# Expert-weight staging, zero source for the sorted rows, and Pool/ACT ordering before the mixer

A Trainium2 kernel in raw Bass, reviewed for correctness before it was run.

## The reference

~~~python
import numpy as np
import jax
import jax.numpy as jnp
def _softmax(x, axis=-1):
    return jax.nn.softmax(x, axis=axis)
def _gelu(x):
    return jax.nn.gelu(x, approximate=True)
def _silu(x):
    return jax.nn.silu(x)
def _sigmoid(x):
    return jax.nn.sigmoid(x)
def _layernorm(x, axis=-1, eps=1e-05):
    m = jnp.mean(x, axis=axis, keepdims=True)
    v = jnp.var(x, axis=axis, keepdims=True)
    return (x - m) / jnp.sqrt(v + eps)
def _scatter_add(tgt, idx, src, axis=0):
    return tgt.at[idx].add(src)
def _segment_sum(src, seg, n):
    return jax.ops.segment_sum(src, seg, n)
kernel_name = 'mk_recurrent_d1_jaxref_r8_bebc3c'
def setup_inputs(seed: int=0):
    np.random.seed(seed)
    _w = jnp.asarray
    def _L0_attn_setup():
        import jax, jax.numpy as jnp
        import numpy as np
        B, T, D, DF, K = (4, 256, 128, 2, 7)
        H = D * DF
        def _causal_dwconv(v, w, b):
            lhs = v.transpose(0, 2, 1)
            rhs = w[:, None, :]
            y = jax.lax.conv_general_dilated(lhs, rhs, window_strides=(1,), padding=[(w.shape[-1] - 1, 0)], dimension_numbers=('NCH', 'OIH', 'NCH'), feature_group_count=w.shape[0])
            return y.transpose(0, 2, 1) + b
        def _ssm(v, log_decay, mix_w, mix_b):
            decay = jax.nn.sigmoid(log_decay)
            a = jnp.broadcast_to(decay, v.shape)
            def comb(c1, c2):
                a1, b1 = c1
                a2, b2 = c2
                return (a1 * a2, b1 * a2 + b2)
            _, y = jax.lax.associative_scan(comb, (a, v), axis=1)
            return y @ mix_w + mix_b
        key = jax.random.key(seed)
        ks = jax.random.split(key, 8)
        sc = 0.02
        return {'x': jax.random.normal(ks[0], (B, T, D), jnp.float32), 'norm_gamma': jnp.ones((D,), jnp.float32), 'norm_beta': jnp.zeros((D,), jnp.float32), 'in_w': jax.random.normal(ks[1], (D, 2 * H), jnp.float32) * sc, 'in_b': jnp.zeros((2 * H,), jnp.float32), 'dw_w': jax.random.normal(ks[2], (H, K), jnp.float32) * sc, 'dw_b': jnp.zeros((H,), jnp.float32), 'log_decay': jax.random.normal(ks[3], (H,), jnp.float32), 'mix_w': jax.random.normal(ks[4], (H, H), jnp.float32) * sc, 'mix_b': jnp.zeros((H,), jnp.float32), 'out_w': jax.random.normal(ks[5], (H, D), jnp.float32) * sc, 'out_b': jnp.zeros((D,), jnp.float32)}
    _L0_attn_in = _L0_attn_setup()
    def _L0_ffn_setup():
        import jax, jax.numpy as jnp
        import numpy as np
        D_MODEL = 128
        HIDDEN = 512
        NUM_EXPERTS = 8
        TOP_K = 2
        DEPTH = 12
        DEPTH_SCALE = 1.0 / np.sqrt(DEPTH)
        key = jax.random.key(seed)
        k_x, k_r, k_g, k_u, k_d = jax.random.split(key, 5)
        s_in = 1.0 / np.sqrt(D_MODEL)
        s_hid = 1.0 / np.sqrt(HIDDEN)
        return {'x': jax.random.normal(k_x, (2, 256, D_MODEL), dtype=jnp.float32), 'Wr': jax.random.normal(k_r, (D_MODEL, NUM_EXPERTS), dtype=jnp.float32) * s_in, 'Wg': jax.random.normal(k_g, (NUM_EXPERTS, D_MODEL, HIDDEN), dtype=jnp.float32) * s_in, 'Wu': jax.random.normal(k_u, (NUM_EXPERTS, D_MODEL, HIDDEN), dtype=jnp.float32) * s_in, 'Wd': jax.random.normal(k_d, (NUM_EXPERTS, HIDDEN, D_MODEL), dtype=jnp.float32) * s_hid}
    _L0_ffn_in = _L0_ffn_setup()
    _d = {'L0_attn_x': _L0_attn_in['x'], 'L0_attn_norm_gamma': _L0_attn_in['norm_gamma'], 'L0_attn_norm_beta': _L0_attn_in['norm_beta'], 'L0_attn_in_w': _L0_attn_in['in_w'], 'L0_attn_in_b': _L0_attn_in['in_b'], 'L0_attn_dw_w': _L0_attn_in['dw_w'], 'L0_attn_dw_b': _L0_attn_in['dw_b'], 'L0_attn_log_decay': _L0_attn_in['log_decay'], 'L0_attn_mix_w': _L0_attn_in['mix_w'], 'L0_attn_mix_b': _L0_attn_in['mix_b'], 'L0_attn_out_w': _L0_attn_in['out_w'], 'L0_attn_out_b': _L0_attn_in['out_b'], 'L0_ffn_Wr': _L0_ffn_in['Wr'], 'L0_ffn_Wg': _L0_ffn_in['Wg'], 'L0_ffn_Wu': _L0_ffn_in['Wu'], 'L0_ffn_Wd': _L0_ffn_in['Wd']}
    _x0 = _d['L0_attn_x']
    _d['L0_attn_x'] = jax.random.normal(jax.random.fold_in(jax.random.key(seed), 1), (16, 512, 128), dtype=_x0.dtype)
    del _x0
    return _d
def reference(L0_attn_x, L0_attn_norm_gamma, L0_attn_norm_beta, L0_attn_in_w, L0_attn_in_b, L0_attn_dw_w, L0_attn_dw_b, L0_attn_log_decay, L0_attn_mix_w, L0_attn_mix_b, L0_attn_out_w, L0_attn_out_b, L0_ffn_Wr, L0_ffn_Wg, L0_ffn_Wu, L0_ffn_Wd):
    def _L0_attn_ref(x, norm_gamma, norm_beta, in_w, in_b, dw_w, dw_b, log_decay, mix_w, mix_b, out_w, out_b):
        import jax, jax.numpy as jnp
        import numpy as np
        B, T, D, DF, K = (4, 256, 128, 2, 7)
        H = D * DF
        def _causal_dwconv(v, w, b):
            lhs = v.transpose(0, 2, 1)
            rhs = w[:, None, :]
            y = jax.lax.conv_general_dilated(lhs, rhs, window_strides=(1,), padding=[(w.shape[-1] - 1, 0)], dimension_numbers=('NCH', 'OIH', 'NCH'), feature_group_count=w.shape[0])
            return y.transpose(0, 2, 1) + b
        def _ssm(v, log_decay, mix_w, mix_b):
            decay = jax.nn.sigmoid(log_decay)
            a = jnp.broadcast_to(decay, v.shape)
            def comb(c1, c2):
                a1, b1 = c1
                a2, b2 = c2
                return (a1 * a2, b1 * a2 + b2)
            _, y = jax.lax.associative_scan(comb, (a, v), axis=1)
            return y @ mix_w + mix_b
        res = x
        mu = x.mean(-1, keepdims=True)
        var = x.var(-1, keepdims=True)
        xn = (x - mu) * jax.lax.rsqrt(var + 1e-05) * norm_gamma + norm_beta
        u = xn @ in_w + in_b
        g, v = jnp.split(u, 2, axis=-1)
        g = jax.nn.sigmoid(g)
        v = _causal_dwconv(v, dw_w, dw_b) + _ssm(v, log_decay, mix_w, mix_b)
        y = g * v @ out_w + out_b
        return res + y
    def _L0_ffn_ref(x, Wr, Wg, Wu, Wd):
        import jax, jax.numpy as jnp
        import numpy as np
        D_MODEL = 128
        HIDDEN = 512
        NUM_EXPERTS = 8
        TOP_K = 2
        DEPTH = 12
        DEPTH_SCALE = 1.0 / np.sqrt(DEPTH)
        B, T, C = x.shape
        flat_x = x.reshape(-1, C)
        logits = flat_x @ Wr
        top_vals, top_idx = jax.lax.top_k(logits, TOP_K)
        rw = jax.nn.softmax(top_vals.astype(jnp.float32), axis=-1).astype(x.dtype)
        combine = jnp.sum(rw[..., None] * jax.nn.one_hot(top_idx, NUM_EXPERTS, dtype=x.dtype), axis=1)
        g = jnp.einsum('nc,ech->neh', flat_x, Wg)
        u = jnp.einsum('nc,ech->neh', flat_x, Wu)
        h = jax.nn.silu(g) * u
        eo = jnp.einsum('neh,ehc->nec', h, Wd) * DEPTH_SCALE
        out = jnp.einsum('ne,nec->nc', combine, eo)
        return out.reshape(B, T, C)
    x = L0_attn_x
    xn = _layernorm(x, axis=-1)
    s = _L0_attn_ref(xn, L0_attn_norm_gamma, L0_attn_norm_beta, L0_attn_in_w, L0_attn_in_b, L0_attn_dw_w, L0_attn_dw_b, L0_attn_log_decay, L0_attn_mix_w, L0_attn_mix_b, L0_attn_out_w, L0_attn_out_b)
    g = _silu(_L0_ffn_ref(xn, L0_ffn_Wr, L0_ffn_Wg, L0_ffn_Wu, L0_ffn_Wd))
    x = x + s * g
    return x
_drawn_inputs = setup_inputs
def setup_inputs(seed=0):
    import zlib
    import numpy as np
    out = dict(_drawn_inputs(seed))
    spreads = {'L0_attn_norm_gamma': (1.0, 0.6),
     'L0_attn_norm_beta': (0.0, 0.8),
     'L0_attn_in_b': (0.0, 0.8),
     'L0_attn_dw_b': (0.0, 2.0),
     'L0_attn_mix_b': (0.0, 2.0),
     'L0_attn_out_b': (0.0, 2.0)}
    factors = {'L0_attn_in_w': 8.0,
     'L0_attn_dw_w': 171.409,
     'L0_attn_log_decay': 8.0,
     'L0_attn_mix_w': 8.0,
     'L0_attn_out_w': 8.0}
    for name, (base, spread) in spreads.items():
        noise = np.random.default_rng([zlib.crc32(name.encode()), seed]).standard_normal(out[name].shape)
        drawn = base * np.exp(spread * noise) if base else spread * noise
        out[name] = jnp.asarray(drawn.astype(out[name].dtype))
    for name, factor in factors.items():
        out[name] = (out[name] * factor).astype(out[name].dtype)
    return out
~~~

## The kernel before

This version failed with a data race:

~~~text
RaceCondition: Single-core race (core 0)
READ(work) without proper synchronization with prior op WRITE(work) which is Activation instruction #81, but this READ is only synchronized with Activation instructions through #54.
Prior Instruction I-1461 : ACT Activation wait:S[g_product]>=1 out=[dt.float32@work_set:[[3072, 128], [1, 512]]] in=[dt.float32@bank3_set:[[512, 128], [1, 512]], dt.float32@params_set+6:[[64, 128], [1, 1]], 1, 0] func=ActivationFunctionType.Sigmoid  update:S[gate_ready]++1
Current Instruction I-564 :  PL TensorTensor wait:S[expert_hi]>=14 out=[dt.float32r@gu_w_set+13312:[[16384, 128], [1, 1024]]] in=[dt.float32@work_set:[[3072, 128], [1, 1024]], dt.float32@gu_w_set+12288:[[16384, 128], [1, 1024]]] op=AluOpType.subtract  update:S[expert_lo]++1
~~~

Parts that the change does not touch are left out, as marked.

~~~python
import concourse.bass as bass
from concourse import mybir
from contextlib import ExitStack
def recurrent_moe_block(nc, x, gamma, beta, in_w, in_b, dw_w, dw_b, log_decay, mix_w, mix_b,
                        out_w, out_b, w_route, w_gate, w_up, w_down, out):
    F32, F32R, I32, U32 = mybir.dt.float32, mybir.dt.float32r, mybir.dt.int32, mybir.dt.uint32
    ALU, ACT, AX = mybir.AluOpType, mybir.ActivationFunctionType, mybir.AxisListType
    P = 128
    B, T, D = x.shape
    H = in_w.shape[1] // 2
    K = dw_w.shape[1]
    E, _, HID = w_gate.shape
    TOPK = 2
    PAD = K - 1
    CB = H // P
    HB = HID // P
    S = T // P
    NS = B * S
    GROUPS = 2
    BG, SG = B // GROUPS, NS // GROUPS
    QT = 4
    NT = -(-(SG * TOPK + E - 1) // 8) * 8
    NQ = NT // QT
    TILES = GROUPS * NT
    EPS = 1e-5
    DEPTH_SCALE = 1.0 / (12 ** 0.5)
    HEAD = 5
    RING = 4
    x_v = x.rearrange("b (j p) d -> b p j d", p=P)
    out_v = out.rearrange("b (j p) d -> b p j d", p=P)
    sorted_x = nc.dram_tensor("sorted_x", [TILES * P, D], F32, kind="Internal").ap()
    sorted_y = nc.dram_tensor("sorted_y", [TILES * P, D], F32, kind="Internal").ap()
# ... lines 33 to 35 left out
    with ctx:
        def sb(name, shape, dt=F32):
            return ctx.enter_context(nc.sbuf_tensor(name, shape, dt))
        def sem(name):
            return ctx.enter_context(nc.semaphore(name))
        xn = sb("xn", [P, NS * D])
        gu_w = sb("gu_w", [P, E * 2 * 2 * HID], F32R)
        dn_w = sb("dn_w", [P, E * 2 * HB * D], F32R)
        inw = sb("inw", [P, 2, 2 * H], F32R)
        mixw = sb("mixw", [P, 2, CB, H], F32R)
# ... lines 46 to 63 left out
        outb_f = sb("outb_f", [1, D])
        work = sb("work", [P, 6 * HID])
        stage = work[:, :].rearrange("p (r n) -> p r n", r=2)
        silu_h = work[:, 0:2 * HID].rearrange("p (r n) -> p r n", r=2)
        x_quad = work[:, 2 * HID:4 * HID].rearrange("p (r n) -> p r n", r=2)
        y_quad = work[:, 4 * HID:6 * HID].rearrange("p (r n) -> p r n", r=2)
        gate = work[:, 0:2 * HID].rearrange("p (c t) -> p c t", c=CB)
        xhl = sb("xhl", [P, 2, 2, P], F32R)
        hhl = sb("hhl", [P, 2, 2, HID], F32R)
        zhl = sb("zhl", [P, 2, T], F32R)
        vpad = sb("vpad", [P, CB, PAD + T])
# ... lines 75 to 86 left out
        def scratch(*shape):
# ... lines 88 to 91 left out
            at[0] += n
            assert at[0] <= RING * S * TOPK * D
            return v if len(shape) == 1 else v.rearrange("p (a b) -> p a b", a=shape[0])
        inw_raw, mixw_raw, outw_raw = scratch(2 * H), scratch(CB * H), scratch(CB * D)
        tri_f = scratch(2 * P)
# ... lines 97 to 110 left out
        banks = [ctx.enter_context(nc.psum_tensor(f"bank{k}", [P, 512], F32)) for k in range(8)]
# ... lines 112 to 117 left out
        s_zero = sem("zeros_built")
        s_zeroed = sem("sorted_x_zeroed")
        s_w = [sem("expert_loaded_0"), sem("expert_loaded_1")]
        s_whi = sem("expert_hi")
        s_wlo = sem("expert_lo")
        s_n = sem("norm_steps")
        s_var = sem("variance_ready")
        s_std = sem("std_ready")
        s_xnr = sem("xn_ready")
        s_xnc = sem("xn_kept")
        s_xt = sem("xn_transposed")
        s_xte = sem("xn_t_ready")
        s_lg = sem("logits_summed")
# ... lines 131 to 170 left out
        s_yh = sem("state_hi")
        s_yl = sem("state_lo")
        s_mx = sem("mix_product")
        s_gv = sem("gated_sum")
        s_gvh = sem("gated_hi")
        s_gvl = sem("gated_lo")
        s_o = sem("out_product")
        s_s = sem("s_ready")
        s_gt = [sem("gather_even"), sem("gather_odd")]
        s_gtb = sem("batches_gathered")
        s_xb = sem("x_back_loaded")
        s_f = sem("combine_steps")
        s_fc = sem("ffn_combined")
        s_fsi = sem("ffn_silu")
        s_fin = sem("result_ready")
        s_out = sem("result_stored")
        block = ctx.enter_context(nc.Block())
        class Linked:
            def __init__(self, engine, counter):
                self.engine, self.counter, self.base, self.n = engine, counter, 0, 0
            def __call__(self, instruction, wait=True):
                self.n += 1
                instruction.then_inc(self.counter, 1)
                if wait:
                    self.engine.wait_ge(self.counter, self.base + self.n)
        XW = 2 * S
        NORM_STEPS = B // 2
        GW = SG * E
        def experts_schedule(first, step, last):
            for k in range(8):
                step(k, k, True)
            with first(1, TILES // 8 - 1) as it:
                for k in range(8):
                    step(it * 8 + k, k, False)
            for k in range(8):
                step(TILES - 8 + k, k, True)
            for k in range(last):
                step(TILES + k, k, True)
        @block.sync
        def _(sp):
            def load_x(step_, par):
                for h in range(2):
                    sp.dma_start(x_in[par].rearrange("p (h j d) -> p h j d", h=2, d=D)[:, h],
                                 x_v[bass.ds(2 * step_ + h, 1)].rearrange("a p j d -> (a p) j d")
                                 ).then_inc(s_x[par], 16)
            load_x(0, 0)
            for dst, src in ((route_w[:, :], w_route),
                             (gamma_c, gamma.rearrange("(p a) -> p a", a=1)),
                             (beta_c, beta.rearrange("(p a) -> p a", a=1)),
                             (inb_c, in_b.rearrange("(c p) -> p c", p=P)),
                             (dww_c.rearrange("p (c k) -> p c k", c=CB),
                              dw_w.rearrange("(c p) k -> p c k", p=P)),
                             (dwb_c, dw_b.rearrange("(c p) -> p c", p=P)),
                             (mixb_c, mix_b.rearrange("(c p) -> p c", p=P)),
                             (ld_c, log_decay.rearrange("(c p) -> p c", p=P)),
                             (outb_f[:, :], out_b.rearrange("(a d) -> a d", a=1))):
                with nc.allow_non_contiguous_dma(reason="a few small parameters"):
                    sp.dma_start(dst, src).then_inc(s_params, 16)
            sp.dma_start(inw_raw, in_w).then_inc(s_mixraw, 16)
            sp.dma_start(mixw_raw.rearrange("p (c n) -> p c n", c=CB),
                         mix_w.rearrange("(c p) n -> p c n", p=P)).then_inc(s_mixraw, 16)
            sp.dma_start(outw_raw.rearrange("p (c n) -> p c n", c=CB),
                         out_w.rearrange("(c p) n -> p c n", p=P)).then_inc(s_mixraw, 16)
            load_x(1, 1)
            sp.wait_ge(s_zero, 1)
            zeros = dn_w[:, (E - 1) * 2 * HID:(E - 1) * 2 * HID + HID].bitcast(F32)
            for half in range(2):
                sp.dma_start(sx_v[half * GROUPS * NQ // 2:(half + 1) * GROUPS * NQ // 2]
                             .rearrange("q p n -> p q n"),
                             zeros.rearrange("p (a n) -> p a n", a=1)
                             .to_broadcast([P, GROUPS * NQ // 2, HID])).then_inc(s_zeroed, 16)
            with sp.Fori(1, NORM_STEPS // 2) as it:
                for par in range(2):
                    sp.wait_ge(s_xnc, 2 * it + par - 1)
                    sp.wait_ge(s_xt, 2 * (2 * it + par - 1))
                    load_x(2 * it + par, par)
            def quad_in(q, slot, reuse):
                if reuse:
                    sp.wait_ge(s_fx, (q - 1) * QT)
                sp.dma_start(x_quad[:, slot, :], sx_v[bass.ds(q, 1)].rearrange("a p n -> (a p) n")
                             ).then_inc(s_q[slot], 16)
            def quad_out(q, slot):
                sp.wait_ge(s_fye, (q + 1) * QT)
                sp.dma_start(sy_v[bass.ds(q, 1)].rearrange("a p n -> (a p) n"), y_quad[:, slot, :]
                             ).then_inc(s_yst[slot], 16)
            sp.wait_ge(s_wlo, 2 * E)
            sp.wait_ge(s_scb, BG)
            quad_in(0, 0, False)
            quad_in(1, 1, False)
            with sp.Fori(1, NQ // 2) as it:
                for slot in range(2):
                    quad_in(2 * it + slot, slot, True)
                    quad_out(2 * it + slot - 2, slot)
            sp.wait_ge(s_scb, 2 * BG)
            with sp.Fori(NQ // 2, NQ) as it:
                for slot in range(2):
                    quad_in(2 * it + slot, slot, True)
                    quad_out(2 * it + slot - 2, slot)
            for slot in range(2):
                quad_out(GROUPS * NQ - 2 + slot, slot)
            def batch_in(b):
                sp.dma_start(x_back.rearrange("p (j d) -> p j d", d=D),
                             x_v[bass.ds(b, 1)].rearrange("a p j d -> (a p) j d")
                             ).then_inc(s_xb, 16)
            def batch_out(b):
                sp.wait_ge(s_fin, b + 1)
                sp.dma_start(out_v[bass.ds(b, 1)].rearrange("a p j d -> (a p) j d"),
                             x_back.rearrange("p (j d) -> p j d", d=D)).then_inc(s_out, 16)
            batch_in(0)
            with sp.Fori(1, B) as b:
                batch_out(b - 1)
                sp.wait_ge(s_out, 16 * b)
                batch_in(b)
            batch_out(B - 1)
            sp.wait_ge(s_out, 16 * B)
        @block.gpsimd
        def _(pool):
            nc.gpsimd.memset(dn_w[:, (E - 1) * 2 * HID:(E - 1) * 2 * HID + HID].bitcast(F32), 0.0
                             ).then_inc(s_zero, 1)
            nc.gpsimd.memset(ident[:, :], 0.0).then_inc(s_const, 1)
            nc.gpsimd.memset(tri_f, 1.0).then_inc(s_tri, 1)
            pool.wait_ge(s_const, 1)
            nc.gpsimd.affine_select(out=ident[:, :], in_=ident[:, :], compare_op=ALU.not_equal,
                                    fill=1.0, base=0, pattern=[[-1, P]], channel_multiplier=1
                                    ).then_inc(s_const, 1)
            pool.wait_ge(s_tri, 1)
            nc.gpsimd.affine_select(out=tri_f[:, 0:P], in_=tri_f[:, 0:P], compare_op=ALU.is_ge,
                                    fill=0.0, base=-1, pattern=[[1, P]], channel_multiplier=-1
                                    ).then_inc(s_tri, 1)
            def load_expert(e, par):
                pool.dma_start(stage[:, par, 0:HID],
                               w_gate[bass.ds(e, 1)].rearrange("a p n -> (a p) n")
                               ).then_inc(s_w[par], 16)
                pool.dma_start(stage[:, par, HID:2 * HID],
                               w_up[bass.ds(e, 1)].rearrange("a p n -> (a p) n")
                               ).then_inc(s_w[par], 16)
                pool.dma_start(stage[:, par, 2 * HID:3 * HID].rearrange("p (h c) -> p h c", c=D),
                               w_down[bass.ds(e, 1)].rearrange("a (h p) c -> (a p) h c", p=P)
                               ).then_inc(s_w[par], 16)
            def split_expert(e, par):
                pool.wait_ge(s_whi, 2 * (e + 1))
                hi = gu_w[:, bass.ds(e * 4 * HID, 2 * HID)].bitcast(F32)
                lo = gu_w[:, bass.ds(e * 4 * HID + 2 * HID, 2 * HID)]
                nc.gpsimd.tensor_tensor(out=lo, in0=stage[:, par, 0:2 * HID], in1=hi,
                                        op=ALU.subtract).then_inc(s_wlo, 1)
                hi = dn_w[:, bass.ds(e * 2 * HID, HID)].bitcast(F32)
                lo = dn_w[:, bass.ds(e * 2 * HID + HID, HID)]
                nc.gpsimd.tensor_tensor(out=lo, in0=stage[:, par, 2 * HID:3 * HID], in1=hi,
                                        op=ALU.subtract).then_inc(s_wlo, 1)
            load_expert(0, 0)
            load_expert(1, 1)
            with pool.Fori(0, E // 2 - 1) as it:
                for par in range(2):
                    split_expert(2 * it + par, par)
                    pool.wait_ge(s_wlo, 2 * (2 * it + par + 1))
                    load_expert(2 * it + par + 2, par)
            def scatter(g):
                pool.wait_ge(s_place, g + 1)
                pool.wait_ge(s_xnc, (g + 1) * NORM_STEPS // GROUPS)
                if g == 0:
                    pool.wait_ge(s_zeroed, 32)
                for b in range(g * BG, (g + 1) * BG):
                    for t in range(b * S, (b + 1) * S):
                        for k in range(TOPK):
                            pool.indirect_dma_start(
                                sorted_x, bass.IndirectOffsetOnAxis(ap=rows[:, k, t:t + 1], axis=0),
                                xn[:, t * D:(t + 1) * D], None).then_inc(s_sc[b % 2], 16)
                    if b > g * BG:
                        confirm(s_sc, s_scb, b - 1)
                confirm(s_sc, s_scb, (g + 1) * BG - 1)
            def confirm(landed, batches, b):
                pool.wait_ge(landed[b % 2], 16 * TOPK * S * (b // 2 + 1))
                pool.sem_inc(batches, 1)
            scatter(0)
            for par in range(2):
                split_expert(E - 2 + par, par)
            scatter(1)
            for b in range(B):
                if b % BG == 0:
                    for slot in range(2):
                        pool.wait_ge(s_yst[slot], 16 * (b // BG + 1) * NQ // 2)
                if b == 0:
                    pool.wait_ge(s_mw, 1)
                if b >= RING:
                    pool.wait_ge(s_fin, b - RING + 1)
                for j in range(S):
                    for k in range(TOPK):
                        t, slot = b * S + j, ((b % RING) * S + j) * TOPK + k
                        pool.indirect_dma_start(
                            ga[:, slot * D:(slot + 1) * D], None, sorted_y,
                            bass.IndirectOffsetOnAxis(ap=rows[:, k, t:t + 1], axis=0)
                        ).then_inc(s_gt[b % 2], 16)
                if b >= 1:
                    confirm(s_gt, s_gtb, b - 1)
            confirm(s_gt, s_gtb, B - 1)
        @block.scalar
        def _(act):
            def norm_step(s, par, first):
                act.wait_ge(s_var, s + 1)
                act.activation(std, var_eps, ACT.Sqrt).then_inc(s_std, 1)
                act.wait_ge(s_w[par], 48 * ((s - par) // 2 + 1) if isinstance(s, int)
                            else 24 * (s - par) + 48)
                act.activation(gu_w[:, bass.ds(s * 4 * HID, 2 * HID)], stage[:, par, 0:2 * HID],
                               ACT.Copy).then_inc(s_whi, 1)
                act.activation(dn_w[:, bass.ds(s * 2 * HID, HID)], stage[:, par, 2 * HID:3 * HID],
                               ACT.Copy).then_inc(s_whi, 1)
                act.wait_ge(s_xnr, s + 1)
                act.activation(xn[:, bass.ds(s * XW * D, XW * D)], x_in[par], ACT.Copy
                               ).then_inc(s_xnc, 1)
                for h in range(2):
                    act.wait_ge(s_xt, 2 * s + h + 1)
                    if not first:
                        act.wait_ge(s_lg, 2 * s + h - 1)
                    act.activation(xn_t[h], banks[h][:, :], ACT.Copy).then_inc(s_xte, 1)
                for h in range(2):
                    act.wait_ge(s_lg, 2 * s + h + 1)
                    act.activation(logits[:, bass.ds((2 * s + h) * S * E, S * E)],
                                   banks[2 + h][:, 0:S * E], ACT.Copy).then_inc(s_lge, 1)
            def route(g):
                act.wait_ge(s_gap, g + 1)
                for k, sign in enumerate((1.0, -1.0)):
                    act.activation(rw[:, k, g * SG:(g + 1) * SG], gap, ACT.Sigmoid, scale=sign
                                   ).then_inc(s_sig, 1)
                act.wait_ge(s_nv, g + 1)
                act.activation(max1, var_n[:, g * SG:(g + 1) * SG], ACT.Sqrt).then_inc(s_nsd, 1)
            norm_step(0, 0, True)
            norm_step(1, 1, False)
            with act.Fori(1, NORM_STEPS // 4) as it:
                for par in range(2):
                    norm_step(2 * it + par, par, False)
            route(0)
            act.wait_ge(s_zeroed, 32)
            with act.Fori(NORM_STEPS // 4, NORM_STEPS // 2) as it:
                for par in range(2):
                    norm_step(2 * it + par, par, False)
            route(1)
            act.wait_ge(s_params, 16 * 9)
            act.activation(decay_c, ld_c, ACT.Sigmoid).then_inc(s_dec, 1)
            def make_z(b, first):
                if first:
                    act.wait_ge(s_xnc, NORM_STEPS)
                    act.wait_ge(s_xt, 2 * NORM_STEPS)
                    act.wait_ge(s_mw, 1)
                else:
                    act.wait_ge(s_zt, b)
                for j in range(S):
                    last = act.activation(z[:, j * D:(j + 1) * D],
                                          xn[:, bass.ds((b * S + j) * D, D)], ACT.Copy,
                                          scale=var_n[:, bass.ds(b * S + j, 1)])
                last.then_inc(s_z, 1)
                act.wait_ge(s_zt, b + 1)
                if not first:
                    act.wait_ge(s_g, 2 * b)
                act.activation(zhl[:, 0, :], banks[0][:, :], ACT.Copy).then_inc(s_zh, 1)
            def v_out(b, c, first):
                act.wait_ge(s_v, 2 * b + c + 1)
                if not first:
                    act.wait_ge(s_yl, 2 * b + c - 1)
                act.activation(vpad[:, c, PAD:PAD + T], banks[1 + c][:, :], ACT.Identity,
                               bias=bias_c[:, CB + c:CB + c + 1]).then_inc(s_ve, 1)
            def tap_and_gate(b, first):
                for c in range(CB):
                    act.wait_ge(s_ve, 2 * b + c + 1)
                    if not first:
                        act.wait_ge(s_gvl, 2 * b + c - 1)
                    act.activation(acc[:, c * T:(c + 1) * T], vpad[:, c, 0:T], ACT.Identity,
                                   scale=dww_c[:, c * K:c * K + 1], bias=addb_c[:, c:c + 1]
                                   ).then_inc(s_t0, 1)
                for c in range(CB):
                    act.wait_ge(s_g, 2 * b + c + 1)
                    act.activation(gate[:, c, :], banks[3 + c][:, :], ACT.Sigmoid,
                                   bias=bias_c[:, c:c + 1]).then_inc(s_ge, 1)
            def mixer_a(b, first):
                make_z(b, first)
                for c in range(CB):
                    v_out(b, c, first)
                tap_and_gate(b, first)
            def mixer_b(b, more, with_final):
                if more:
                    make_z(b + 1, False)
                for c in range(CB):
                    act.wait_ge(s_y, 2 * b + c + 1)
                    if not (isinstance(b, int) and b == 0):
                        act.wait_ge(s_o, b)
                    act.activation(chl[:, 0, c, :], vpad[:, c, PAD:PAD + T], ACT.Copy
                                   ).then_inc(s_yh, 1)
                if more:
                    for c in range(CB):
                        v_out(b + 1, c, False)
                act.wait_ge(s_mx, 2 * b + 2)
                for c in range(CB):
                    act.wait_ge(s_gv, 2 * b + c + 1)
                    act.activation(chl[:, 0, c, :], acc[:, c * T:(c + 1) * T], ACT.Copy
                                   ).then_inc(s_gvh, 1)
                if with_final:
                    final(b - HEAD)
                if more:
                    tap_and_gate(b + 1, False)
            def final(b):
                act.wait_ge(s_fc, b + 1)
                v = ga[:, bass.ds((b % RING) * S * TOPK * D, S * TOPK * D)] \
                    .rearrange("p (j k d) -> p j k d", j=S, k=TOPK)[:, :, 0, :]
                act.activation(v, v, ACT.Silu).then_inc(s_fsi, 1)
            mixer_a(0, True)
            mixer_b(0, True, False)
            with act.Fori(1, HEAD - 1) as b:
                mixer_b(b, True, False)
            mixer_b(HEAD - 1, False, False)
            def expert_step(i, k, ends):
                nxt, prev, old = i + 1, i - 1, i - 2
                if not ends or nxt < TILES:
                    x_hi(nxt, (k + 1) % 2, ends)
                if not ends or i < TILES:
                    act.wait_ge(s_fg, i + 1)
                    if not ends or i >= 2:
                        act.wait_ge(s_ft, i - 1)
                    act.activation(silu_h[:, k % 2, :], banks[1 + k % 2][:, :], ACT.Silu
                                   ).then_inc(s_fs, 1)
                if not ends or 0 <= prev < TILES:
                    act.wait_ge(s_ft, prev + 1)
                    if not ends or prev >= 2:
                        act.wait_ge(s_fy, prev - 1)
                    act.activation(hhl[:, (k - 1) % 2, 0, :], banks[5 + (k - 1) % 2][:, :], ACT.Copy
                                   ).then_inc(s_fhh, 1)
                if not ends or 0 <= old < TILES:
                    slot, sub = ((k - 2) // QT) % 2, (k - 2) % QT
                    act.wait_ge(s_fy, old + 1)
                    if sub == 0 and (not ends or old >= 2 * QT):
                        act.wait_ge(s_yst[slot], 16 * (old // (2 * QT)) if ends
                                    else 2 * (old - 4 * slot))
                    act.activation(y_quad[:, slot, sub * D:(sub + 1) * D], banks[7][:, 0:D],
                                   ACT.Copy).then_inc(s_fye, 1)
            def x_hi(i, par, ends):
                act.wait_ge(s_fx, i + 1)
                if not ends or i >= 2:
                    act.wait_ge(s_fu, i - 1)
                act.activation(xhl[:, par, 0, :], banks[0][:, 0:P], ACT.Copy).then_inc(s_fxh, 1)
            act.wait_ge(s_gv, 2 * HEAD)
            x_hi(0, 0, True)
# ... lines 510 to 521 left out
        def _(dve):
            V = nc.vector
# ... lines 524 to 533 left out
            NORM_LINKS = 12
            def norm_step(s, par):
                norm.base, norm.n = s * NORM_LINKS, 0
                xs = x_in[par]
                dve.wait_ge(s_x[par], 32 * ((s - par) // 2 + 1) if isinstance(s, int)
                            else 16 * (s - par) + 32)
                for j in range(XW):
                    last = V.bn_stats(stats[:, j, :], xs[:, j * D:(j + 1) * D])
# ... lines 542 to 568 left out
                norm(V.tensor_tensor(out=newton, in0=rstd, in1=rstd, op=ALU.mult))
                norm(V.tensor_tensor(out=var_n[:, bass.ds(s * XW, XW)], in0=newton,
                                     in1=var, op=ALU.mult))
                assert norm.n == NORM_LINKS
            link = Linked(dve, s_r)
            def by_tile(a, n=E):
# ... lines 575 to 583 left out
            def route(g):
# ... lines 585 to 661 left out
                link(V.tensor_tensor(out=v, in0=max2, in1=gap, op=ALU.mult))
            half = NORM_STEPS // 4
            for g in range(GROUPS):
                with dve.Fori(g * half, (g + 1) * half) as it:
                    for par in range(2):
                        norm_step(2 * it + par, par)
                route(g)
            link = Linked(dve, s_prep)
# ... lines 670 to 683 left out
            link(V.tensor_copy(outb[:, 2, :], ones_f[0:1, :].to_broadcast([1, D])))
            dve.wait_ge(s_lg, 2 * NORM_STEPS)
            link(V.memset(vpad[:, :, 0:PAD], 0.0))
            dve.sem_inc(s_mw, 1)
            steps = Linked(dve, s_c)
            MIXER_LINKS = CB * (K - 1) + 2 * CB
            def z_lo(b, first):
                dve.wait_ge(s_zh, b + 1)
                if not first:
                    dve.wait_ge(s_g, 2 * b)
                V.tensor_tensor(out=zhl[:, 1, :], in0=banks[0][:, :], in1=zhl[:, 0, :].bitcast(F32),
# ... lines 695 to 711 left out
            def s_out(b):
                dve.wait_ge(s_o, b + 1)
                dve.wait_ge(s_scb, b + 1)
                v = xn[:, bass.ds(b * S * D, S * D)]
                V.tensor_tensor(out=v, in0=v, in1=banks[7][:, :], op=ALU.add).then_inc(s_s, 1)
            def mixer_b(b, more, with_final):
# ... lines 718 to 735 left out
                for c in range(CB):
                    split(b, c, acc[:, c * T:(c + 1) * T], s_gvh, s_gvl)
                assert steps.n == MIXER_LINKS
                if with_final:
                    finish(b - HEAD)
                s_out(b)
            combine_steps = Linked(dve, s_f)
            def combine(b):
                combine_steps.base, combine_steps.n = b * 2, 0
                dve.wait_ge(s_gtb, b + 1)
                v = ga[:, bass.ds((b % RING) * S * TOPK * D, S * TOPK * D)] \
                    .rearrange("p (j k d) -> p j k d", j=S, k=TOPK)
                for j in range(S):
                    last = V.tensor_scalar(out=v[:, j, 0, :], in0=v[:, j, 0, :],
                                           scalar1=rw[:, 0, bass.ds(b * S + j, 1)], scalar2=None,
                                           op0=ALU.mult)
                combine_steps(last)
                for j in range(S):
                    last = V.scalar_tensor_tensor(out=v[:, j, 0, :], in0=v[:, j, 1, :],
                                                  scalar=rw[:, 1, bass.ds(b * S + j, 1)],
                                                  in1=v[:, j, 0, :], op0=ALU.mult, op1=ALU.add)
                last.then_inc(s_fc, 1)
            def finish(b):
                combine_steps.base, combine_steps.n = b * 2 + 1, 0
                dve.wait_ge(s_fsi, b + 1)
                dve.wait_ge(s_s, b + 1)
                v = ga[:, bass.ds((b % RING) * S * TOPK * D, S * TOPK * D)] \
                    .rearrange("p (j k d) -> p j k d", j=S, k=TOPK)[:, :, 0, :]
                s_b = xn[:, bass.ds(b * S * D, S * D)].rearrange("p (j d) -> p j d", d=D)
                combine_steps(V.tensor_tensor(out=v, in0=v, in1=s_b, op=ALU.mult))
                dve.wait_ge(s_xb, 16 * (b + 1))
# ... lines 767 to 779 left out
            def expert_step(i, k, ends):
# ... lines 781 to 788 left out
                if not ends or 0 <= i - 1 < TILES:
                    par = (k - 1) % 2
                    dve.wait_ge(s_fhh, i)
                    V.tensor_tensor(out=hhl[:, par, 1, :], in0=banks[5 + par][:, :],
                                    in1=hhl[:, par, 0, :].bitcast(F32), op=ALU.subtract
                                    ).then_inc(s_fhl, 1)
            x_lo(0, 0)
# ... lines 796 to 804 left out
        def _(pe):
            mm = nc.tensor.matmul
            def three(out_ps, stat, mov, start, stop):
                mm(out_ps, stat[0], mov[0], start=start, stop=False)
                mm(out_ps, stat[0], mov[1], start=False, stop=False)
                return mm(out_ps, stat[1], mov[0], start=False, stop=stop)
            def norm_step(s, par, first):
                pe.wait_ge(s_xnr, s + 1)
                for h in range(2):
                    if not first:
                        pe.wait_ge(s_xte, 2 * s + h - 1)
                    for j in range(S):
                        t = h * S + j
                        last = nc.tensor.transpose(banks[h][:, j * P:(j + 1) * P],
                                                   x_in[par][:, t * D:(t + 1) * D], ident[:, :])
                    last.then_inc(s_xt, 1)
                for h in range(2):
                    pe.wait_ge(s_xte, 2 * s + h + 1)
                    if not first:
                        pe.wait_ge(s_lge, 2 * s + h - 1)
                    for j in range(S):
# ... lines 826 to 836 left out
            pe.wait_ge(s_tri, 4)
            norm_step(0, 0, True)
            norm_step(1, 1, False)
            with pe.Fori(1, NORM_STEPS // 4) as it:
                for par in range(2):
                    norm_step(2 * it + par, par, False)
            count(0)
            with pe.Fori(NORM_STEPS // 4, NORM_STEPS // 2) as it:
                for par in range(2):
                    norm_step(2 * it + par, par, False)
            count(1)
            pe.wait_ge(s_mixraw, 48)
# ... lines 849 to 851 left out
            last.then_inc(s_bmm, 1)
            def z_turn(b, first):
                pe.wait_ge(s_z, b + 1)
                if first:
                    pe.wait_ge(s_mw, 1)
                else:
                    pe.wait_ge(s_zl, b)
                for j in range(S):
                    last = nc.tensor.transpose(banks[0][:, j * P:(j + 1) * P],
                                               z[:, j * D:(j + 1) * D], ident[:, :])
                last.then_inc(s_zt, 1)
            def project(b, first):
                pe.wait_ge(s_zl, b + 1)
                for kind, done, emptied, bank in ((1, s_v, s_ve, 1), (0, s_g, s_ge, 3)):
                    for c in range(CB):
                        if not first:
                            pe.wait_ge(emptied, 2 * b + c - 1)
                        n = (kind * CB + c) * P
                        three(banks[bank + c][:, :], [inw[:, l, n:n + P] for l in range(2)],
                              [zhl[:, l, :] for l in range(2)], True, True).then_inc(done, 1)
            def mixer_b(b, more, with_final):
# ... lines 873 to 876 left out
                for m in range(CB):
# ... lines 878 to 881 left out
                    last.then_inc(s_mx, 1)
                if not (isinstance(b, int) and b == 0):
                    pe.wait_ge(s_s, b)
                pe.wait_ge(s_gvl, 2 * b + 2)
# ... lines 886 to 899 left out
            def x_turn(i, k, ends):
                slot, sub = (k // QT) % 2, k % QT
                if sub == 0:
                    pe.wait_ge(s_q[slot], 16 * (i // (2 * QT) + 1) if ends
                               else 2 * (i - 4 * slot) + 16)
                if not ends or i >= 1:
                    pe.wait_ge(s_fxl, i)
                nc.tensor.transpose(banks[0][:, 0:P], x_quad[:, slot, sub * P:(sub + 1) * P],
                                    ident[:, :]).then_inc(s_fx, 1)
            def expert_step(i, k, ends):
                if k == 0:
                    experts.clear()
                    for n in range(-2 if not ends or i >= 2 else 0, 8 if not ends or i < TILES else 0):
                        experts[n] = pe.value_load(tile_expert[0:1, bass.ds(i + n, 1)],
                                                   min_val=0, max_val=E - 1)
                if not ends or i + 1 < TILES:
                    x_turn(i + 1, (k + 1) % 8, ends)
                if not ends or i < TILES:
                    w = experts[k] * (4 * HID)
                    pe.wait_ge(s_fxl, i + 1)
                    for half, done, emptied in ((0, s_fg, s_fs), (1, s_fu, s_fh)):
                        if not ends or i >= 2:
                            pe.wait_ge(emptied, i - 1)
                        three(banks[1 + 2 * half + k % 2][:, :],
                              [xhl[:, k % 2, l, :] for l in range(2)],
                              [gu_w[:, bass.ds(w + l * 2 * HID + half * HID, HID)]
                               for l in range(2)], True, True).then_inc(done, 1)
                if not ends or 0 <= i - 1 < TILES:
# ... lines 928 to 935 left out
                if not ends or 0 <= i - 2 < TILES:
                    par = k % 2
                    w = experts[k - 2] * (2 * HID)
                    pe.wait_ge(s_fhl, i - 1)
                    if not ends or i - 2 >= 1:
                        pe.wait_ge(s_fye, i - 2)
                    for n in range(HB):
                        last = three(banks[7][:, 0:D],
                                     [hhl[:, par, l, n * P:(n + 1) * P] for l in range(2)],
                                     [dn_w[:, bass.ds(w + l * HID + n * D, D)] for l in range(2)],
                                     n == 0, n == HB - 1)
                    last.then_inc(s_fy, 1)
            experts = {}
            pe.wait_ge(s_wlo, 2 * E)
            pe.wait_ge(s_s, HEAD)
            x_turn(0, 0, True)
# ... lines 952 to 958 left out
_INS = ['L0_attn_x', 'L0_attn_norm_gamma', 'L0_attn_norm_beta', 'L0_attn_in_w', 'L0_attn_in_b',
        'L0_attn_dw_w', 'L0_attn_dw_b', 'L0_attn_log_decay', 'L0_attn_mix_w', 'L0_attn_mix_b',
        'L0_attn_out_w', 'L0_attn_out_b', 'L0_ffn_Wr', 'L0_ffn_Wg', 'L0_ffn_Wu', 'L0_ffn_Wd']
def kernel(**inputs):
# ... lines 963 to 968 left out
    for name in _INS:
        a = _np.ascontiguousarray(inputs[name])
        arrays[f"in_{name}_dram"] = a
        args.append(nc.dram_tensor(f"in_{name}_dram", a.shape, _mybir.dt.from_np(a.dtype),
                                   kind="ExternalInput").ap())
    shape = arrays["in_L0_attn_x_dram"].shape
    args.append(nc.dram_tensor("out_dram", shape, _mybir.dt.float32, kind="ExternalOutput").ap())
# ... lines 976 to 979 left out
~~~

## The change

The staging buffer for expert weights shares `work` with the mixer's `gate`, so all eight experts should be split before the first gate is written. ACT now converts two experts in each of the first four norm steps. Pool splits the last pair before the first scatter, and ACT waits for all sixteen splits before its first gate write. The zero source for `sorted_x` moves from the last expert's slot in `dn_w` to `hhl`, so converting expert 7 no longer has to wait for the zeroing DMAs. SP also computes one wait target ahead of its waits with `snap`.

~~~diff
--- before.py
+++ after.py
@@ -232,18 +232,19 @@
             sp.dma_start(outw_raw.rearrange("p (c n) -> p c n", c=CB),
                          out_w.rearrange("(c p) n -> p c n", p=P)).then_inc(s_mixraw, 16)
             load_x(1, 1)
             sp.wait_ge(s_zero, 1)
-            zeros = dn_w[:, (E - 1) * 2 * HID:(E - 1) * 2 * HID + HID].bitcast(F32)
+            zeros = hhl[:, 0, 0, :].bitcast(F32)
             for half in range(2):
                 sp.dma_start(sx_v[half * GROUPS * NQ // 2:(half + 1) * GROUPS * NQ // 2]
                              .rearrange("q p n -> p q n"),
                              zeros.rearrange("p (a n) -> p a n", a=1)
                              .to_broadcast([P, GROUPS * NQ // 2, HID])).then_inc(s_zeroed, 16)
             with sp.Fori(1, NORM_STEPS // 2) as it:
                 for par in range(2):
+                    transposed = sp.snap(4 * it + 2 * par - 2)
                     sp.wait_ge(s_xnc, 2 * it + par - 1)
-                    sp.wait_ge(s_xt, 2 * (2 * it + par - 1))
+                    sp.wait_ge(s_xt, transposed)
                     load_x(2 * it + par, par)
             def quad_in(q, slot, reuse):
                 if reuse:
                     sp.wait_ge(s_fx, (q - 1) * QT)
@@ -284,9 +285,9 @@
             batch_out(B - 1)
             sp.wait_ge(s_out, 16 * B)
         @block.gpsimd
         def _(pool):
-            nc.gpsimd.memset(dn_w[:, (E - 1) * 2 * HID:(E - 1) * 2 * HID + HID].bitcast(F32), 0.0
+            nc.gpsimd.memset(hhl[:, 0, 0, :].bitcast(F32), 0.0
                              ).then_inc(s_zero, 1)
             nc.gpsimd.memset(ident[:, :], 0.0).then_inc(s_const, 1)
             nc.gpsimd.memset(tri_f, 1.0).then_inc(s_tri, 1)
             pool.wait_ge(s_const, 1)
@@ -340,11 +341,11 @@
                 confirm(s_sc, s_scb, (g + 1) * BG - 1)
             def confirm(landed, batches, b):
                 pool.wait_ge(landed[b % 2], 16 * TOPK * S * (b // 2 + 1))
                 pool.sem_inc(batches, 1)
-            scatter(0)
             for par in range(2):
                 split_expert(E - 2 + par, par)
+            scatter(0)
             scatter(1)
             for b in range(B):
                 if b % BG == 0:
                     for slot in range(2):
@@ -364,17 +365,17 @@
                     confirm(s_gt, s_gtb, b - 1)
             confirm(s_gt, s_gtb, B - 1)
         @block.scalar
         def _(act):
-            def norm_step(s, par, first):
+            def norm_step(s, par, first, with_experts=False):
                 act.wait_ge(s_var, s + 1)
                 act.activation(std, var_eps, ACT.Sqrt).then_inc(s_std, 1)
-                act.wait_ge(s_w[par], 48 * ((s - par) // 2 + 1) if isinstance(s, int)
-                            else 24 * (s - par) + 48)
-                act.activation(gu_w[:, bass.ds(s * 4 * HID, 2 * HID)], stage[:, par, 0:2 * HID],
-                               ACT.Copy).then_inc(s_whi, 1)
-                act.activation(dn_w[:, bass.ds(s * 2 * HID, HID)], stage[:, par, 2 * HID:3 * HID],
-                               ACT.Copy).then_inc(s_whi, 1)
+                for n in range(2 if with_experts else 0):
+                    act.wait_ge(s_w[n], 48 * (s + 1))
+                    act.activation(gu_w[:, bass.ds((2 * s + n) * 4 * HID, 2 * HID)],
+                                   stage[:, n, 0:2 * HID], ACT.Copy).then_inc(s_whi, 1)
+                    act.activation(dn_w[:, bass.ds((2 * s + n) * 2 * HID, HID)],
+                                   stage[:, n, 2 * HID:3 * HID], ACT.Copy).then_inc(s_whi, 1)
                 act.wait_ge(s_xnr, s + 1)
                 act.activation(xn[:, bass.ds(s * XW * D, XW * D)], x_in[par], ACT.Copy
                                ).then_inc(s_xnc, 1)
                 for h in range(2):
@@ -392,15 +393,15 @@
                     act.activation(rw[:, k, g * SG:(g + 1) * SG], gap, ACT.Sigmoid, scale=sign
                                    ).then_inc(s_sig, 1)
                 act.wait_ge(s_nv, g + 1)
                 act.activation(max1, var_n[:, g * SG:(g + 1) * SG], ACT.Sqrt).then_inc(s_nsd, 1)
-            norm_step(0, 0, True)
-            norm_step(1, 1, False)
+            norm_step(0, 0, True, True)
+            norm_step(1, 1, False, True)
             with act.Fori(1, NORM_STEPS // 4) as it:
                 for par in range(2):
-                    norm_step(2 * it + par, par, False)
+                    norm_step(2 * it + par, par, False, True)
+            assert NORM_STEPS // GROUPS * 2 == E
             route(0)
-            act.wait_ge(s_zeroed, 32)
             with act.Fori(NORM_STEPS // 4, NORM_STEPS // 2) as it:
                 for par in range(2):
                     norm_step(2 * it + par, par, False)
             route(1)
@@ -435,8 +436,10 @@
                         act.wait_ge(s_gvl, 2 * b + c - 1)
                     act.activation(acc[:, c * T:(c + 1) * T], vpad[:, c, 0:T], ACT.Identity,
                                    scale=dww_c[:, c * K:c * K + 1], bias=addb_c[:, c:c + 1]
                                    ).then_inc(s_t0, 1)
+                if first:
+                    act.wait_ge(s_wlo, 2 * E)
                 for c in range(CB):
                     act.wait_ge(s_g, 2 * b + c + 1)
                     act.activation(gate[:, c, :], banks[3 + c][:, :], ACT.Sigmoid,
                                    bias=bias_c[:, c:c + 1]).then_inc(s_ge, 1)
~~~

## The check

The check is the build for the chip, then a run in the instruction-level simulator with its race detector on. The run must end, and the outputs must be finite and agree with the reference within bounds. The ways it can end:

A. it passes
B. a data race: two accesses to the same memory (SBUF, PSUM or DRAM) that nothing orders, a PSUM bank conflict among them
C. a semaphore race: a wait that different increments can meet, or an increment or clear that is not ordered with a wait and can change what the wait sees
D. deadlock or hang: instructions wait on each other for ever, whether the build finds the cycle, the simulator stops, or the run times out
E. NaN or inf turns up in an output or on the way
F. wrong values: finite, but they differ from the reference by more than the check allows
G. a read of memory that was never written or still holds another tile's data, or an access out of bounds
H. the build refuses the kernel: no space, an operand or instruction that the hardware rules do not allow, or a check of the builder such as low-precision accumulation
I. the chip stops the program with an error

## The review, before the run

Sizes: B=16, S=4, E=8, HID=512, NORM_STEPS=8, GROUPS=2, NQ=18, TILES=144.

**The reported race (`stage` against `gate`).** `gate` is `work[:, 0:1024]`; stage half 0 is columns 0–1535. Pool's last stage reads are the splits of experts 6 and 7. Each split increments `s_wlo` twice, so eight experts give 16. ACT now runs `act.wait_ge(s_wlo, 2 * E)` before its first Sigmoid into `gate`. The wait is under `if first`, but ACT runs in order, so later writes inherit it. SP's first `x_quad` load already waits for the same count. Closed.

**Expert counts.** Step s converts experts 2s and 2s+1. Each half receives 48 per load, and `act.wait_ge(s_w[n], 48 * (s + 1))` asks for 48, 96, 144 and 192. Four loads per half give exactly 192. The next load into a half needs this step's `s_whi`, so no later increment can satisfy the wait early. The ACT loop `Fori(1, NORM_STEPS // 4)` has one trip, s=2 and 3. The largest index is expert 7, within `gu_w` and `dn_w`. `s_whi` rises by 4 per step to 16, and Pool's last wait is 16.

**Stage reuse.** `load_expert(e+2)` follows `split_expert(e)`, which waits for ACT's reads through `s_whi`, and then Pool waits for its own split through `s_wlo`. Safe.

**Deadlock.** ACT step s needs loads whose only ACT dependency is step s-1. Pool's splits of 6 and 7 need ACT step 3 only. `scatter(0)` then needs `s_place`, four `s_xnc` increments and `s_zeroed`, none of which waits on the gate. DVE's `s_out(0)` waits for `s_scb`, which comes after the scatter and does not feed the splits. No cycle.

**Zero source.** The Pool memset of `hhl[:, 0, 0, :]` signals `s_zero`, and SP waits for it before both broadcast DMAs. Pool waits `s_zeroed >= 32` before scattering, so `sorted_x` is ordered. The slice is [128, 512], the same shape and bitcast as before.

The first expert write to that slice is ACT's `hhl` copy, which waits for `s_ft` from PE. PE first waited `s_s >= HEAD`; DVE's `s_out` waited for `s_scb`; Pool raised `s_scb` only after `s_zeroed`. SP's quad loads give a second path. So removing ACT's `s_zeroed` wait is safe for `hhl` as an expert buffer.

**Least trust.** The storage of `chl` is not shown, and its shape matches `hhl` (2 × 2 × 512). If it were a view of `hhl`, ACT's `chl[:, 0, c, :]` copy for batch 0 would not be ordered behind Pool's `s_zeroed` wait. The new `s_wlo` wait would not help, because the splits now precede Pool's `s_zeroed` wait. The names suggest separate tensors, and a rough column count leaves room for one, but no visible line shows the storage of `chl`.

**SP snap.** `4 * it + 2 * par - 2` equals `2 * (2 * it + par - 1)`: 2, 4, 6, 8, 10, 12 for steps 2–7. PE raises `s_xt` twice per step, so this still means step s-2 is transposed before `x_in[par]` is overwritten.

**Later phases.** The earlier run stopped in the first mixer batch, so this version's expert and combine phases are unproven. In the visible code, quad reuse (`(q - 1) * QT`), y stores (16 per pair of quads), `hhl` reuse (`s_fy >= prev - 1`) and bank 0 (`s_fxl`, with DVE after `s_fxh`) all count correctly. Leaving the mixer, PE's waits on `s_gvl` and `s_s` cover banks 3–7.

**Numerics.** Each hi/lo split is unchanged; only its time moves. Every weight slot and the zero slice are written before being read.

Chances: A 64%, B 19%, C 2%, D 4%, E 1%, F 4%, G 2%, H 3%, I 1%.

Forecast: A.

## The result

The version passed the check.

## Why

The earlier run names the missing order exactly. Its reader is `expert_hi`≥14, which is `2 * (e + 1)` for e = 6, and its output `gu_w_set+13312` is 6·2048 + 1024. So it is Pool's gate/up split of expert 6, reading `stage[:, 0, 0:1024]`. Its writer waits `S[g_product]>=1`, so it is the gate of batch 0, c = 0.

The old ACT code counts to the same place, from 1. Eight norm steps of 8 activations, two routes of 3 and `decay_c` make 71. Batch 0 then has 4 `z` copies, `zhl`, two `vpad` and two `acc` activations, which reach 80, so the Sigmoid is #81. #54 is step 6's `dn_w` copy, which raised `s_whi` to 14. Pool was ordered after that copy, and nothing ordered the gate against the split.

**The gate.** `act.wait_ge(s_wlo, 2 * E)` now precedes the first Sigmoid into `gate`. In the code shown Pool alone raises `s_wlo`, twice for each of 8 experts, so 16 means every split has ended. ACT reaches later gate writes in order after that wait. The gate covers columns 0–1023, so of the last pair only expert 6's first split overlaps it, and by the count a target of 13 would already cover that (not run). A target of 12 would have left the reported pair unordered (not run). The wait also covers ACT's own earlier reads of `stage`, through `s_whi` and Pool's split.

**Progress.** By the gate, ACT has finished steps 0–3 and raised `s_whi` to 16. Pool's last pair stands before `scatter(0)` and needs no more than that. By reading, the ACT wait alone would also close the race with the old Pool order, only later; this was not run.

**Staging counts.** Step s waits `48 * (s + 1)` on each half: 48, 96, 144, 192. Each half gets four loads of 48. Expert 2s+n sits in half n, matching `load_expert`. Step 1 needs experts 2 and 3, whose loads need only the splits fed by step 0. Indexing the half by the step's `par` would have converted the wrong expert (not run).

**The zero source.** Expert 7 is now converted in step 3, and ACT's `s_zeroed` wait is gone. In the code shown, `hhl[:, 0, 0, :]` is first rewritten in the expert phase. There ACT waits for PE; PE has passed `pe.wait_ge(s_s, HEAD)`; DVE raised `s_s` after `dve.wait_ge(s_scb, b + 1)`; Pool raised `s_scb` after `pool.wait_ge(s_zeroed, 32)`.

**SP's target.** `4 * it + 2 * par - 2` gives 2, 4, 6, 8, 10, 12, the same values as the old expression.

**Not settled.** The pass covers the whole change at once, so it does not show which parts were needed. What the `snap` changes beyond the form of the expression is not shown. Where `chl` is stored is not shown either; the pass says only that the check reported no fault there.

## On a chip

The pass leaves accuracy on a chip open: the Trainium skill's page "ScalarE: Activation LUTs" says activation functions are evaluated as piecewise cubics and gives a measured error of up to 58 ULP for sqrt, and no chip run of the Sqrt, Sigmoid and Silu chain is shown. How long the added `s_wlo` wait holds ACT on a chip is also not shown.

## The review in hindsight

The forecast was right, and the deciding step was sound: it tied `act.wait_ge(s_wlo, 2 * E)` to sixteen increments from Pool, then asked whether the splits could wait on anything behind the gate. Tracing the removed `s_zeroed` wait through `s_scb` and `s_s` to the first `hhl` write was equally necessary, because a removed wait can drop an order that other accesses relied on.

Two statements were less worked out than they could be. "The earlier run stopped in the first mixer batch" was given without support; `S[g_product]>=1` and the count to #81 place the reported write in that batch, but how far the engines had run when the check stopped is not printed. The review also did not identify the racing read as expert 6, nor note that expert 7's half lies outside the gate's columns, so the slack in the target of 16 went unseen.

The doubt about `chl` was fair, since its storage is not visible, and it was rightly kept as a chance and not made the forecast.

## What to carry to other kernels

Where one buffer serves two phases, the first write of the later phase must be ordered after every overlapping access of the earlier one, whichever engine makes it; a wait on the data's producer does not by itself cover the data's readers. A race message can be located by arithmetic: its offsets, wait values and instruction counts name the expert, the batch and the last ordered instruction. When a temporary source moves and a wait is dropped with it, follow the new buffer's next writer back to the completion of the DMAs that read it.
